# A change to a kernel

A Trainium2 kernel in Tile. Each change is traced through the code before it is run; then its result is given, and at the end why.

## The inputs

From the reference program:

~~~python
kernel_name = 'mk_adaln_d2_jaxref_r8_7e34f6'
~~~

The reference program's inputs, by name, type and shape:

~~~text
L0_attn_x: float32 [8, 256, 128]
L0_attn_W_qkv: float32 [128, 384]
L0_attn_b_qkv: float32 [384]
L0_attn_W_out: float32 [128, 128]
L0_attn_b_out: float32 [128]
L0_ffn_Wfc_s: float32 [128, 512]
L0_ffn_bfc_s: float32 [512]
L0_ffn_Wproj_s: float32 [512, 128]
L0_ffn_bproj_s: float32 [128]
L0_ffn_Wr: float32 [128, 8]
L0_ffn_Wfc: float32 [8, 128, 512]
L0_ffn_bfc: float32 [8, 512]
L0_ffn_Wproj: float32 [8, 512, 128]
L0_ffn_bproj: float32 [8, 128]
L0_c: float32 [8, 128]
L0_wmod: float32 [128, 768]
L1_attn_w_q: float32 [16, 64, 128]
L1_attn_w_k: float32 [16, 64, 128]
L1_attn_w_v: float32 [16, 64, 128]
L1_attn_w_o: float32 [128, 1024]
L1_ffn_gate_w: float32 [128, 16]
L1_ffn_gate_b: float32 [16]
L1_ffn_shared_wg: float32 [128, 64]
L1_ffn_shared_wu: float32 [128, 64]
L1_ffn_shared_wd: float32 [64, 128]
L1_ffn_experts_wg: float32 [16, 128, 64]
L1_ffn_experts_wu: float32 [16, 128, 64]
L1_ffn_experts_wd: float32 [16, 64, 128]
L1_c: float32 [8, 128]
L1_wmod: float32 [128, 768]
~~~

## The kernel

This version passes the check below. Parts that the changes do not touch are left out, as marked.

~~~python
import math
from contextlib import ExitStack
import concourse.bass as bass
import concourse.tile as tile
from concourse import mybir
from concourse.masks import make_causal_mask, make_identity
from concourse._compat import with_exitstack
F32 = mybir.dt.float32
BF16 = mybir.dt.bfloat16
I32 = mybir.dt.int32
AF = mybir.ActivationFunctionType
ALU = mybir.AluOpType
AX = mybir.AxisListType
P = 128
B, S = 8, 256
NT = B * S
TW = 512
NW = NT // TW
NTT = NT // P
# ... lines 20 to 22 left out
E0, FC = 8, 4
E1, I1 = 16, 64
EPS = 1e-5
# ... lines 26 to 33 left out
def general_path(ctx: ExitStack, tc: tile.TileContext, i: dict, out: bass.AP):
    nc = tc.nc
    const = ctx.enter_context(tc.tile_pool(name="const", bufs=1))
    w1p = ctx.enter_context(tc.tile_pool(name="w1", bufs=1))
    xp = ctx.enter_context(tc.tile_pool(name="x", bufs=1))
    lnp = ctx.enter_context(tc.tile_pool(name="ln", bufs=2))
    small = ctx.enter_context(tc.tile_pool(name="small", bufs=4))
    ps = ctx.enter_context(tc.tile_pool(name="ps", bufs=1, space=bass.MemoryType.PSUM))
    def ps_a(shape, name):
        return ps.tile(shape, F32, tag="a", bufs=3, name=name)
    def ps_b(shape, name):
        return ps.tile(shape, F32, tag="b", bufs=2, name=name)
    def ps_c(shape, name):
        return ps.tile(shape, F32, tag="c", bufs=1, name=name)
    def ps_d(shape, name):
        return ps.tile(shape, F32, tag="d", bufs=2, name=name)
# ... lines 50 to 69 left out
    w0p = l0.enter_context(tc.tile_pool(name="w0", bufs=1))
# ... lines 71 to 73 left out
    wout = load(w0p, "wout", nc.gpsimd)
# ... lines 75 to 81 left out
    eps = const.tile([P, 1], F32, name="eps")
# ... lines 83 to 106 left out
    def modulation(n):
        sc = small.tile([P, B], F32, tag="sc", name=f"sc{n}")
        nc.scalar.activation(sc, cT[n], AF.Silu)
        mp = ps_c([P, 6, B], f"mp{n}")
        for k in range(6):
            nc.tensor.matmul(out=mp[:, k, :], lhsT=wmod[n][:, bass.ts(k, P)], rhs=sc, start=True, stop=True)
        md = const.tile([P, 6, B], F32, tag=f"md{n}", name=f"md{n}")
        nc.vector.tensor_copy(md, mp)
        for k in (1, 4):
            nc.vector.tensor_scalar_add(md[:, k, :], md[:, k, :], 1.0)
        for k in (2, 5):
            neg = small.tile([P, B], F32, tag="neg", name=f"neg{n}{k}")
            sign = small.tile([P, B], F32, tag="sign", name=f"sign{n}{k}")
            g = md[:, k, :]
            nc.vector.tensor_scalar(neg, g, -1.0, None, ALU.mult)
            nc.vector.tensor_scalar(sign, g, 0.0, 2.0, ALU.is_ge, ALU.mult)
            nc.vector.tensor_tensor(neg, neg, g, ALU.max)
            nc.vector.tensor_scalar(neg, neg, 0.25, None, ALU.max)
            nc.vector.scalar_tensor_tensor(g, sign, -1.0, neg, ALU.add, ALU.mult)
        return md
    md = [modulation(n) for n in range(2)]
    def layernorm(w, m, ks, kc, tag):
        nt = TW // P
# ... lines 130 to 133 left out
        mv = small.tile([P, nt, 2], F32, tag="mv", name=f"mv{tag}")
# ... lines 135 to 137 left out
        rstd = small.tile([P, nt, 1], F32, tag="rstd", name=f"rstd{tag}")
# ... lines 139 to 154 left out
    def attention(pool, dh, project, scores, finish, layer):
# ... lines 156 to 175 left out
        def stage_transpose(b, g, part):
# ... lines 177 to 181 left out
            pt = pool.tile([P, 4, P], F32, tag="pt", bufs=3, name=f"pt{tag}")
            evacuate(pt, tp)
            state["pt", b, g, part] = pt
        def stage_values(b, g, part):
            pt = state.pop(("pt", b, g, part))
# ... lines 187 to 234 left out
    def top2_weights(pool, p, ne, tag):
        shape = [P, NTT, ne]
        rk = rank[:, E1 - ne :].unsqueeze(1).to_broadcast(shape)
        work = pool.tile(shape, F32, tag="tw", name=f"tw{tag}")
        eq = pool.tile(shape, F32, tag="teq", name=f"teq{tag}")
        sel = pool.tile(shape, F32, tag="tsel", name=f"tsel{tag}")
        best = [pool.tile([P, NTT, 1], F32, tag=f"tb{k}", name=f"tb{k}{tag}") for k in range(2)]
# ... lines 242 to 258 left out
    def router_logits(wr, ne, tag):
        lg = ps_c([P, NTT, ne], f"lg{tag}")
# ... lines 261 to 264 left out
    def gate_rows(pool, gates, tag):
        nt, ne = gates.shape[1], gates.shape[2]
# ... lines 267 to 274 left out
    with tc.tile_pool(name="at0", bufs=2) as ap0:
# ... lines 276 to 304 left out
        def finish0(b, osb):
# ... lines 306 to 308 left out
            aT = ap0.tile([P, S], F32, tag="aT", name=f"aT0_{b}")
# ... lines 310 to 314 left out
            xb = batch_cols(x, b)
# ... lines 316 to 321 left out
    with tc.tile_pool(name="ff0", bufs=2) as fp0, tc.tile_pool(name="rt0", bufs=1) as rp0:
        lg = router_logits(l0_wr, E0, "0")
        shape = [P, NTT, E0]
        pr = rp0.tile(shape, F32, name="pr0")
        red = rp0.tile([P, NTT, 1], F32, name="red0")
# ... lines 327 to 332 left out
        gates0 = top2_weights(rp0, pr, E0, "0")
# ... lines 334 to 346 left out
        def ffn0_project(w, e, hs, gb):
# ... lines 348 to 357 left out
            if e == E0:
                for j in range(TW // S):
                    b = w * (TW // S) + j
                    xb = batch_cols(x, b)
# ... lines 362 to 374 left out
    with tc.tile_pool(name="at1", bufs=2) as ap1:
# ... lines 376 to 416 left out
        def finish1(b, osb):
            aT = ap1.tile([P, NC1, S], F32, tag="aT", name=f"aT1_{b}")
# ... lines 419 to 428 left out
            xb = batch_cols(x, b)
# ... lines 430 to 433 left out
    with tc.tile_pool(name="ff1", bufs=3) as fp1, tc.tile_pool(name="rt1", bufs=1) as rp1:
        lg = router_logits(w1["gate_w"], E1, "1")
        pr = rp1.tile([P, NTT, E1], F32, name="pr1")
# ... lines 437 to 439 left out
        NP = E1 // 2
# ... lines 441 to 455 left out
        def ffn1_project(w, p, a):
# ... lines 457 to 460 left out
            if p == NP:
                t = fp1.tile([P, TW], F32, tag="t", name=f"tf1_{w}")
                nc.vector.tensor_tensor(t, h[w], outs[w], ALU.add)
                for j in range(TW // S):
                    b = w * (TW // S) + j
                    xb = batch_cols(x, b)
# ... lines 467 to 469 left out
                ot = ps_b([P, TW // P, P], f"ot_{w}")
# ... lines 471 to 482 left out
def fast_path(ctx: ExitStack, tc: tile.TileContext, i: dict, out: bass.AP, bad: bass.AP):
    nc = tc.nc
    const = ctx.enter_context(tc.tile_pool(name="const", bufs=1))
    w1p = ctx.enter_context(tc.tile_pool(name="w1", bufs=1))
    xp = ctx.enter_context(tc.tile_pool(name="x", bufs=1))
    lnp = ctx.enter_context(tc.tile_pool(name="ln", bufs=2))
    small = ctx.enter_context(tc.tile_pool(name="small", bufs=4))
# ... lines 490 to 493 left out
    w0p = l0.enter_context(tc.tile_pool(name="w0", bufs=1))
    ap0 = l0.enter_context(tc.tile_pool(name="at0", bufs=2))
    pp_scope = ExitStack()
    pp = pp_scope.enter_context(tc.tile_pool(name="ps0", bufs=2, space=bass.MemoryType.PSUM))
    def ps_ln(shape, name):
        return pp.tile(shape, F32, tag="p", name=name)
# ... lines 500 to 503 left out
    TT = TW // P
# ... lines 505 to 516 left out
    wout = load(w0p, "wout", nc.sync)
# ... lines 518 to 521 left out
    g12 = xp.tile([P, NTT, 2], F32, name="g12")
# ... lines 523 to 525 left out
    eps = const.tile([P, 1], F32, name="eps")
# ... lines 527 to 530 left out
    allb = const.tile([P, P], BF16, name="allb")
# ... lines 532 to 549 left out
    before = const.tile([P, P], BF16, name="before")
# ... lines 551 to 573 left out
    GB, GA, SB, CB, BG, SA, CA = range(7)
# ... lines 575 to 579 left out
    def modulation(n):
        mp = ps_ln([P, 7, B], f"mp{n}")
        for k, what in enumerate((SA, CA, GA, SB, CB, GB)):
            nc.tensor.matmul(
                out=mp[:, what, :], lhsT=wmod[n][:, bass.ts(k, P)], rhs=silu_c[n], start=True, stop=True
            )
        m = md[n]
        nc.vector.tensor_copy(m[:, SA:, :], mp[:, SA:, :])
        nc.vector.tensor_scalar_add(m[:, CA, :], m[:, CA, :], 1.0)
        nc.vector.tensor_copy(m[:, 0:BG, :], mp[:, 0:BG, :])
    def finish_modulation(n):
        m = md[n]
        nc.vector.tensor_scalar_add(m[:, CB, :], m[:, CB, :], 1.0)
        for k in (GA, GB):
            neg = small.tile([P, B], F32, tag="neg", name=f"neg{n}{k}")
            sign = small.tile([P, B], F32, tag="sign", name=f"sign{n}{k}")
            g = m[:, k, :]
            nc.vector.tensor_scalar(neg, g, -1.0, None, ALU.mult)
            nc.vector.tensor_scalar(sign, g, 0.0, 2.0, ALU.is_ge, ALU.mult)
            nc.vector.tensor_tensor(neg, neg, g, ALU.max)
            nc.vector.tensor_scalar(neg, neg, 0.25, None, ALU.max)
            nc.vector.scalar_tensor_tensor(g, sign, -1.0, neg, ALU.add, ALU.mult)
        nc.vector.tensor_scalar(m[:, BG, :], m[:, GA, :], bout, None, ALU.mult)
    def rows_of(n, m):
        rp = ps_ln([7 * B, P], f"mr{n}")
        nc.tensor.transpose(rp, m.rearrange("p k b -> p (k b)"), ident)
        rows = small.tile([7 * B, P], F32, tag="mrows", bufs=2, name=f"mrows{n}")
        nc.vector.tensor_copy(rows, rp)
        rd = dram.tile([7, B, P], F32, name=f"mrd{n}")
        nc.sync.dma_start(out=rd.rearrange("k b p -> (k b) p"), in_=rows)
        return rd
    def spread(t, rd, first, n):
        nc.sync.dma_start(
            out=t.rearrange("p k b c -> p (k b c)"),
            in_=rd[first : first + n].rearrange("k b c -> (k b c)").partition_broadcast(P),
        )
    mdb0 = w0p.tile([P, 4, B, P], F32, name="mdb0")
    def layernorm_steps(w, m, ks, kc, tag, ps_, tokens=None):
        measure, normalise, modulate = layernorm_parts(w, m, ks, kc, tag, ps_, tokens)
# ... lines 619 to 622 left out
    def layernorm_parts(w, m, ks, kc, tag, ps_, tokens=None, tiles=range(TT)):
        kept = []
        nt = len(tiles)
        by_power = tag.startswith(('0', '1a0'))
        def measure():
            st = small.tile([P, nt, 6], F32, tag="st", name=f"st{tag}")
            mv = small.tile([P, nt, 2], F32, tag="mv", name=f"mv{tag}")
            for k, j in enumerate(tiles):
                nc.vector.bn_stats(st[:, k, :], x[w][:, j, :])
            for k in range(nt):
# ... lines 633 to 639 stand in the diff
            rstd, mv = kept.pop(), kept.pop()
            if not by_power:
                nc.scalar.activation(rstd, mv[:, :, 1:2], AF.Sqrt, bias=eps)
                nc.vector.reciprocal(rstd, rstd)
            xn = lnp.tile([P, nt, P], F32, tag="xn", name=f"xn{tag}")
            for k, j in enumerate(tiles):
                nc.vector.tensor_scalar(
                    xn[:, k, :], x[w][:, j, :], mv[:, k, 0:1], rstd[:, k, :], ALU.subtract, ALU.mult
                )
            kept.append(xn)
        def modulate():
# ... lines 651 to 660 left out
            if tokens:
                tokens(w, xn)
        return [measure, normalise, modulate]
    def of_batches(rows, w):
        return rows[:, bass.ts(w, 2), :].unsqueeze(2).to_broadcast([P, 2, 2, P])
# ... lines 666 to 670 left out
    def batch_cols(tiles, b):
        return tiles[b * S // TW][:, bass.ds(b * S % TW, S)]
    def batch_tokens(b):
        return x[b // 2][:, bass.ts(b % 2, 2), :]
    def judge(r):
        g = good[:, 0 : r.shape[1]]
        nc.vector.scalar_tensor_tensor(g, r, R_MIN, g, ALU.is_ge, ALU.mult)
        nc.vector.scalar_tensor_tensor(g, r, R_MAX, g, ALU.is_le, ALU.mult)
    def causal(pt):
        nc.gpsimd.affine_select(
            out=pt, in_=pt, compare_op=ALU.is_ge, fill=0.0, base=0,
            pattern=[[0, pt.shape[1]], [1, P]], channel_multiplier=-1,
        )
# ... lines 684 to 686 left out
                scores(*units[n])
                also(n)
            if n >= lag:
                values(*units[n - lag])
# ... lines 691 to 697 stand in the diff
        work = pool.tile(shape, F32, tag="tw", name=f"tw{tag}")
        eq = pool.tile(shape, F32, tag="teq", name=f"teq{tag}")
        top = pool.tile([P, shape[1], 1], F32, tag="ttop", name=f"ttop{tag}")
        for k in range(2):
            src = p if k == 0 else work
            nc.vector.tensor_reduce(best[:, :, k : k + 1], src, AX.X, ALU.max)
            nc.vector.tensor_tensor(eq, src, best[:, :, k : k + 1].to_broadcast(shape), ALU.is_equal)
            nc.vector.tensor_tensor(eq, eq, rk, ALU.mult)
# ... lines 706 to 712 stand in the diff
            self.pool, self.tag, self.ne, self.nt, self.nd = pool, tag, ne, nt, nd
            self.cap = cap = nt * P
            self.placed = 0
            f32 = lambda shape, name: pool.tile(shape, F32, name=f"{name}{tag}")
            self.s12 = f32([P, nt, 2, ne], "s12")
            self.slot = f32([P, nt, 2], "slot")
            self.region = f32([P, ne], "region")
            self.seen = pool.tile([P, nt + 1, ne], BF16, name=f"seen{tag}")
            self.yidx = pool.tile([P, nt, 2], I32, name=f"yidx{tag}")
            self.rowi = pool.tile([P, nd], I32, name=f"rowi{tag}")
            self.widx = pool.tile([P, nd], I32, name=f"widx{tag}")
            self.xs = dram.tile([ne * cap, P], F32, name=f"xs{tag}")
# ... lines 725 to 730 stand in the diff
            m = zero.shape[1]
            self.fill = nc.sync.dma_start(
                out=self.xs.rearrange("(p a) c -> p (a c)", p=P).rearrange("p (n m) -> p n m", m=m),
                in_=zero.unsqueeze(1).to_broadcast([P, self.ne * self.cap // m, m]),
            ).ins
            self.scatters = []
        def place(self, *args):
            for _ in self.place_steps(*args):
                pass
        def place_steps(self, first, nt, tokens, ps_):
            n = self.n = self.placed
            self.placed += 1
# ... lines 743 to 757 stand in the diff
            nc.vector.tensor_tensor(pick, s, at.unsqueeze(2).to_broadcast([P, nt, 2, ne]), ALU.mult)
            slot = self.slot[:, bass.ds(first, nt)]
            nc.vector.tensor_reduce(slot, pick, AX.X, ALU.add)
            idx = self.tmp([P, nt, 2], "idx", I32)
# ... lines 762 to 772 stand in the diff
            if len(self.scatters) + 1 < 2 * self.nt:
                if self.scatters:
                    tc.declare_no_dep(ins, group=group, reason="different rows")
                    tc.add_manual_dep(ins, self.fill.name, WAIT, reason="rows are cleared first")
# ... lines 777 to 781 left out
        def tables(self, *args):
            for _ in self.tables_steps(*args):
                pass
        def tables_steps(self, ps_, rows):
            ne, nd, cap = self.ne, self.nd, self.cap
            self.n = "t"
            once = lambda shape, name: self.tmp(shape, name, bufs=1)
            cnt = ps_([P, ne], f"cnt{self.tag}")
            nc.tensor.matmul(out=cnt, lhsT=allb, rhs=self.seen[:, self.nt, :], start=True, stop=True)
# ... lines 791 to 793 left out
            more = once([P, ne, nm], "more")
            nc.vector.tensor_tensor(
                more, cnt.unsqueeze(2).to_broadcast([P, ne, nm]), steps.unsqueeze(1).to_broadcast([P, ne, nm]),
                ALU.is_gt,
            )
            nmore = once([P, ne, 1], "nmore")
            nc.vector.tensor_reduce(nmore, more, AX.X, ALU.add)
            first = once([P, ne, 1], "first")
# ... lines 802 to 813 left out
            nc.vector.tensor_tensor(
                on_, tiles.unsqueeze(2).to_broadcast([P, nd, ne]), first_r.to_broadcast([P, nd, ne]), ALU.is_ge
            )
            expert = once([P, nd, 1], "expert")
            nc.vector.tensor_reduce(expert, on_, AX.X, ALU.add)
            nc.vector.tensor_tensor(on_, on_, begin.to_broadcast([P, nd, ne]), ALU.mult)
            row = once([P, nd, 1], "row")
            nc.vector.tensor_reduce(row, on_, AX.X, ALU.max)
# ... lines 822 to 825 left out
            nc.vector.tensor_scalar(self.rowi, rown, float(P), float(ne * cap - P), ALU.add, ALU.min)
            wnum = -float(P)
            if rows:
# ... lines 829 to 833 left out
            yield
            nt = self.s12.shape[1]
            shape = [P, nt, 2, ne]
            picks = once(shape, "picks")
            q = once([P, nt, 2], "q")
            s12, slot = self.s12, self.slot
            nc.vector.tensor_tensor(
# ... lines 841 to 846 stand in the diff
            nc.vector.tensor_scalar(jump, jump, float((ne - 1) * P), None, ALU.add)
# ... lines 848 to 853 stand in the diff
            nc.vector.tensor_tensor(far, far, jumps, ALU.mult)
            nc.vector.tensor_tensor(slot, slot, far, ALU.add)
            nc.vector.scalar_tensor_tensor(slot, q, float(P) / cap, slot, ALU.mult, ALU.add)
            nc.vector.tensor_copy(self.yidx, slot)
        def row_starts(self, d, n):
            _, starts = nc.values_load_multi_w_load_instructions(
                self.rowi[0:1, d : d + n], engines=[mybir.EngineType.SP], min_val=0,
                max_val=self.ne * self.cap - P,
# ... lines 862 to 864 left out
        def load_rows(self, xg, d, r=None):
            r = self.row_starts(d, 1)[0] if r is None else r
            nc.sync.dma_start(out=xg, in_=self.xs[bass.ds(r, P), :])
        def load_weights(self, wt, packed, d):
            nc.gpsimd.indirect_dma_start(
                out=wt, out_offset=None, in_=packed,
                in_offset=bass.IndirectOffsetOnAxis(ap=self.widx[:, d : d + 1], axis=0),
            )
        def gather(self, yg, j):
            for k in range(2):
                nc.gpsimd.indirect_dma_start(
                    out=yg[:, k, :], out_offset=None, in_=self.ys[:, :],
                    in_offset=bass.IndirectOffsetOnAxis(ap=self.yidx[:, j, k : k + 1], axis=0),
                )
    measure, normalise, modulate = layernorm_parts(0, md[0], SA, CA, "0a0", ps_ln)
# ... lines 880 to 888 left out
    SPANS0 = ((0, 2), (2, 2), (4, 2), (6, 1), (7, 1))
    most = xp.tile([P, 1], F32, name="most")
    st0 = {}
    def project0(b):
# ... lines 893 to 899 left out
        for j in range(4):
            nc.scalar.activation(
                qm[:, j, :], qk[:, 0, :], AF.Identity, bias=jb[:, j : j + 1], scale=jm[:, j : j + 1]
            )
        st0["qk", b] = qm, k
    def project_v0(b):
        hb = batch_cols(h, b)
        vp = ps_ln([P, 2, P], f"vp0_{b}")
# ... lines 908 to 911 left out
        nc.vector.tensor_tensor(
            vm[b % 3].rearrange("p k a (m c) -> p k (a m) c", m=2)[:, :, :, 0:D0],
            vp.rearrange("p k (h d) -> p k h d", d=D0),
            bv.rearrange("p (h d) -> p h d", d=D0).unsqueeze(1).to_broadcast([P, 2, H, D0]), ALU.add,
        )
    def scores0(b, u, between):
        qm, k = st0["qk", b]
        pt = ap0.tile([P, 4, 512], F32, tag="pt", bufs=4, name=f"pt0_{b}_{u}")
        cols = bass.ts(u // 2, P)
        for half in range(2):
            sc = pp.tile([P, 2, 512], F32, tag="s", name=f"sc0_{b}_{u}_{half}")
            for n in range(2):
                r = bass.ts(2 * half + n, 32)
                rhs = qm[r, bass.ts(u, 2), :] if u < 2 else qm[r, :, P:]
                nc.tensor.matmul(
                    out=sc[:, n, :].rearrange("p (a q) -> p a q", q=rhs.shape[2]), lhsT=k[r, cols], rhs=rhs,
# ... lines 928 to 938 stand in the diff
    def values0(b, u):
        v = vm[b % 3]
        pt = st0.pop(("pt", b, u))
        if u == 0:
            st0["o", b] = pp.tile([P, 2, S], F32, tag="o", name=f"o0_{b}")
        o = st0["o", b]
        for n in range(2 if u < 2 else 4):
            j = 2 * u + n if u < 2 else n
            for g in range(4):
                q = bass.ds(0, S) if u < 2 else bass.ds(P, P)
                nc.tensor.matmul(
                    out=o[bass.ts(g, 32), j // 2, q], lhsT=v[:, u // 2, 2 * g + j // 2, bass.ds(24 * (j % 2), 32)],
                    rhs=pt[:, g, bass.ts(n, S if u < 2 else P)],
                    start=(u == 0 and n == 0), stop=(u == 2 and n == 3), skip_group_check=True,
                )
    def normalise0(b):
        o = st0.pop(("o", b))
        ot = ap0.tile([P, 2, S // 32, 32], F32, tag="ot", bufs=1, name=f"ot0_{b}")
        nc.vector.transpose(ot.rearrange("p s k c -> p (s k c)"), o.rearrange("p s q -> p (s q)"))
        r = rs0[:, b]
        nc.vector.reciprocal(r, ot[:, :, :, 16:18])
        at = ap0.tile([P, S // 32, 2, 2, D0], F32, tag="t", name=f"at0_{b}")
        for s in range(2):
            nc.vector.tensor_tensor(
                at[:, :, s], ot[:, s, :, 0:16].rearrange("p k (m d) -> p k m d", m=2),
                r[:, s].unsqueeze(3).to_broadcast([P, S // 32, 2, D0]), ALU.mult,
            )
        aT = ap0.tile([P, S], F32, tag="aT", name=f"aT0_{b}")
        nc.vector.transpose(aT, at.rearrange("p k s m d -> p (k s m d)"))
        st0["aT", b] = aT
    def add_bias(w):
        nc.vector.tensor_tensor(by_batch(x[w]), by_batch(x[w]), of_batches(mdb0[:, BG - 1], w), ALU.add)
    def finish0(b):
        aT = st0.pop(("aT", b))
        xb = batch_tokens(b)
# ... lines 974 to 983 stand in the diff
    def norm0(bs):
        kept = []
        name = f"0b{bs[0]}"
        def tokens():
            ht = tokens0[bs] = ap0.tile([P, 2 * bs[1], P], F32, tag="ht", bufs=2, name=f"ht{name}")
            nc.gpsimd.tensor_tensor(by_batch(ht), by_batch(kept[0]), rows_of_span(mdb0[:, CB - 1], bs), ALU.mult)
            nc.gpsimd.tensor_tensor(by_batch(ht), by_batch(ht), rows_of_span(mdb0[:, SB - 1], bs), ALU.add)
        first = 2 * (bs[0] % 2)
        return [
            *layernorm_parts(
                bs[0] // 2, md[0], SB, CB, name, ps_ln, lambda w, xn: kept.append(xn),
                range(first, first + 2 * bs[1]),
            ),
            tokens,
        ]
    def route0(bs):
        nt = 2 * bs[1]
        first = 2 * bs[0]
        ts = bass.ds(first, nt)
        name = f"0_{bs[0]}"
        shape = [P, nt, E0]
        lg = ps_ln(shape, f"lg{name}")
# ... lines 1006 to 1035 stand in the diff
            for k in range(2):
                c = 2 * half + k
                nc.tensor.matmul(out=hp[:, k, :], lhsT=wsh[:, bass.ts(c, P)], rhs=h[w], start=True, stop=True)
            for k in range(2):
                c = 2 * half + k
# ... lines 1041 to 1052 stand in the diff
            for c in range(FC):
                nc.tensor.matmul(
                    out=y[:, j, :], lhsT=hs[:, c, bass.ts(j, P)], rhs=wsh[:, bass.ds(WF + c * P, P)],
# ... lines 1056 to 1061 stand in the diff
        if w == 2:
            yield
        nc.vector.tensor_tensor(x[w], x[w], t, ALU.add)
    NTI = E0 + (2 * NT - 2) // P
    places = (("vm0", 1), ("vm1", 1), ("vm2", 1), ("qm", 2), ("qm", 2))
    tl = {}
    def fetch_weights0(n):
        tag, bufs = places[n % 5]
        wt = tl["w", n] = ap0.tile([P, WPK], F32, tag=tag, bufs=bufs, name=f"wt_{n}")
        if n < E0:
            nc.sync.dma_start(out=wt, in_=i["wpk"][bass.ts(n, P), :])
        else:
            z0.load_weights(wt, i["wpk"], n - E0)
    def fetch_rows0(n):
        xg = tl["x", n] = ap0.tile([P, P], F32, tag="xg", bufs=6, name=f"xg_{n}")
        if n < E0:
            if n < len(wst):
                tl["w", n] = wst[n]
            nc.sync.dma_start(out=xg, in_=z0.xs[bass.ds(n * z0.cap, P), :])
        else:
            z0.load_rows(xg, n - E0)
    def turn0(n):
        xT_ps = ps_ln([P, P], f"xT_{n}")
        nc.tensor.transpose(xT_ps, tl.pop(("x", n)), ident)
        xT = tl["xT", n] = ap0.tile([P, P], F32, tag="xT", bufs=2, name=f"xTs_{n}")
        nc.vector.tensor_copy(xT, xT_ps)
    def hidden0(n):
        xT, wt = tl.pop(("xT", n)), tl["w", n]
        hp = pp.tile([P, FC, P], F32, tag="s", name=f"hp_{n}")
        hs = tl["hs", n] = ap0.tile([P, FC, P], F32, tag="hst", bufs=3, name=f"hst_{n}")
# ... lines 1092 to 1095 left out
    def tile_project0(n):
        hs, wt = tl.pop(("hs", n)), tl.pop(("w", n))
        y = pp.tile([P, P], F32, tag="o", name=f"yt_{n}")
        for c in range(FC):
# ... lines 1100 to 1106 stand in the diff
    def gather0(pool, b, j):
        if j == 0:
            tl["yg", b] = pool.tile([P, 2, 2, P], F32, tag="yg", bufs=3, name=f"yg_{b}")
        z0.gather(tl["yg", b][:, j], 2 * b + j)
    def combine0(pool, b):
        yg = tl.pop(("yg", b))
        t = pool.tile([P, 2, P], F32, tag="t", name=f"tc_{b}")
        for j in range(2):
            g = g12[:, 2 * b + j, :]
            nc.vector.tensor_scalar(t[:, j, :], yg[:, j, 0, :], g[:, 0:1], None, ALU.mult)
            nc.vector.scalar_tensor_tensor(t[:, j, :], yg[:, j, 1, :], g[:, 1:2], t[:, j, :], ALU.mult, ALU.add)
        nc.vector.tensor_tensor(t, t, gb0[:, b : b + 1, :].to_broadcast([P, 2, P]), ALU.mult)
        xb = batch_tokens(b)
        nc.vector.tensor_tensor(xb, xb, t, ALU.add)
    early, ends, behind = {}, {}, {}
    def at(n, *steps):
        early.setdefault(n, []).extend(steps)
    def at_end(n, *steps):
        ends.setdefault(n, []).extend(steps)
    def at_head(n, head, step):
        behind.setdefault(n, {}).setdefault(head, []).append(step)
    def one(steps):
# ... lines 1129 to 1137 stand in the diff
        n = 6 * w - 6
        at_end(n, measure)
        at(n + 1, normalise)
        at_end(n + 3, modulate)
        at_end(n + 8, lambda w=w: add_bias(w))
    for b in range(B - 1):
        at_end(3 * b + 4, lambda b=b: normalise0(b))
        if b < B - 2:
            at(3 * b + 6, lambda b=b: finish0(b))
        else:
            at_end(3 * b + 5, lambda b=b: finish0(b))
    ways = {}
    for bs in SPANS0[:3]:
        n = 3 * sum(bs) + 3
        measure, normalise, modulate, tokens = norm0(bs)
        go = ways[bs] = one(route0(bs))
        at(n, measure)
        at_end(n, normalise)
# ... lines 1156 to 1168 stand in the diff
    clear_vm(1)
    other_constants()
    zero = ap0.tile([P, 512], F32, tag="hst", bufs=3, name="zero")
    nc.gpsimd.memset(zero, 0.0)
    clear_vm(2)
    z0 = Sorted(xp, "0", E0, NTT, (2 * NT - 2) // P)
    z1 = Sorted(xp, "1", E1, 3 * TT, ND1)
    gates = ap0.tile([P, NTT, 32], F32, bufs=1, name="gates")
    rs0 = ap0.tile([P, B, 2, S // 32, 2], F32, bufs=1, name="rs0")
    wst = []
    def set_up():
        rd0 = rows_of(0, md[0])
        spread(mdb0, rd0, GA, 4)
        spread(gb0.unsqueeze(1), rd0, GB, 1)
# ... lines 1183 to 1187 left out
        z0.clear(zero)
        z1.clear(zero)
        for e in range(E0 - 3):
            wst.append(ap0.tile([P, WPK], F32, bufs=1, name=f"wst{e}"))
            nc.sync.dma_start(out=wst[e], in_=i["wpk"][bass.ts(e, P), :])
        nc.gpsimd.memset(gates, 0.0)
        nc.gpsimd.memset(gates[:, :, E0 : E0 + 1], 1.0)
# ... lines 1195 to 1205 left out
        if n > 1:
            values0(*divmod(n - 2, 3))
        for step in ends.pop(n, ()):
            step()
# ... lines 1210 to 1267 stand in the diff
        if n + 1 < NTI:
            turn0(n + 1)
        if n < NTI:
# ... lines 1271 to 1278 stand in the diff
        gather0(ap0, 0, j)
    shared_hidden0(3)
    shared_project0(3)
    combine0(ap0, 0)
    for step in layernorm_parts(0, md[1], SA, CA, "1a0", ps_ln, tiles=range(2)):
        step()
    one(shared_add0(3))()
# ... lines 1286 to 1288 left out
    lp = l1.enter_context(tc.tile_pool(name="l1", bufs=2))
# ... lines 1290 to 1295 left out
    gates1 = lp.tile([P, TT, E1], F32, bufs=1, name="gates1")
    last12 = lp.tile([P, TT, 2, E1], F32, bufs=1, name="last12")
    on = lp.tile([P, 4, 32], F32, bufs=1, name="on")
# ... lines 1299 to 1314 left out
    def project_v1(b, u):
        hb = batch_cols(h, b)
        half, j = divmod(u, 2)
        if j == 0:
            st1["v", b, half] = lp.tile([P, 2, 512], F32, tag="v", bufs=3, name=f"v1_{b}_{half}")
# ... lines 1320 to 1325 left out
    def scores1(b, u, between):
        q, k = st1.pop(("q", b, u)), st1.pop(("k", b, u))
        for m in range(2):
            c = 2 * u + m
            sc = pp.tile([P, 2, 512], F32, tag="s", name=f"sc1_{b}_{c}")
            pt = lp.tile([P, 2, 384], F32, tag="pt", bufs=4, name=f"pt1_{b}_{c}")
# ... lines 1332 to 1382 left out
    def normalise1(b, u):
        aT = st1["ou", b]
        nc.vector.tensor_tensor(aT[:, :, u, :], aT[:, :, u, :], st1["rb", b][:, :, u, :], ALU.mult)
    def spread_last():
        aT = st1["ou", B - 1]
# ... lines 1388 to 1395 left out
    def finish1(b):
        aT = st1.pop(("ou", b))
        shape = [P, 2, P]
# ... lines 1399 to 1405 left out
        xb = batch_tokens(b)
# ... lines 1407 to 1411 left out
    tokens1 = {}
    def norm1(bs):
        kept = []
        name = f"{bs[0]}_{bs[1]}"
        def tokens():
            ht = tokens1[bs] = lp.tile([P, 2 * bs[1], P], F32, tag="ht", name=f"ht1_{name}")
            nc.gpsimd.tensor_tensor(by_batch(ht), by_batch(kept[0]), rows_of_span(mdb1[:, CB], bs), ALU.mult)
            nc.gpsimd.tensor_tensor(by_batch(ht), by_batch(ht), rows_of_span(mdb1[:, SB], bs), ALU.add)
# ... lines 1420 to 1423 left out
        return [
# ... lines 1425 to 1428 left out
            tokens, add_h,
        ]
    def route1(bs):
        nt = 2 * bs[1]
        t = bass.ds(2 * bs[0], nt)
        name = f"1_{bs[0]}"
        shape = [P, nt, E1]
        lg = ps_ln(shape, f"lg{name}")
        for j in range(nt):
            c = bass.ts(2 * (bs[0] % 2) + j, P)
            nc.tensor.matmul(out=lg[:, j, :], lhsT=h[bs[0] // 2][:, c], rhs=w1["gate_w"], start=True, stop=True)
        p = lp.tile(shape, F32, tag="pr", name=f"p{name}")
        nc.vector.tensor_tensor(p, lg, gate_b.unsqueeze(1).to_broadcast(shape), ALU.add)
        nc.scalar.activation(p, p, AF.Exp, scale=-1.0)
        yield
        nc.vector.tensor_scalar(p, p, 1.0, None, ALU.add)
        nc.vector.reciprocal(p, p)
        sparse = bs[0] < 2 * LAST
        part = bass.ds(2 * (bs[0] % 2), nt)
        s = z1.s12[:, t] if sparse else last12[:, part]
        g = g12_1[:, t]
        yield from top2_steps(lp, p, s, g, name)
        yield
        red = lp.tile([P, nt, 1], F32, tag="red", name=f"red{name}")
        nc.vector.tensor_tensor(red, g[:, :, 0:1], g[:, :, 1:2], ALU.add)
        nc.vector.reciprocal(red, red)
# ... lines 1455 to 1461 stand in the diff
    NQ = (E1 + ND1) // 4
    starts = []
    def fetch_rows1(m):
        xg = sq["x", m] = lp.tile([P, 4, P], F32, tag="xg", bufs=4, name=f"xg1_{m}")
        if m < E1 // 4:
            nc.sync.dma_start(
                out=xg, in_=z1.xs.rearrange("(e r) c -> r e c", r=z1.cap)[0:P, bass.ts(m, 4), :]
            )
        else:
            for t in range(4):
                z1.load_rows(xg[:, t, :], 4 * m + t - E1, starts.pop(0))
    def find_rows1(m):
        starts.extend(z1.row_starts(4 * m - E1, 4))
    def fetch_weights1(m):
        tag, n = {4: ("wt", 2), 5: ("wt", 2), 9: ("rb", 1)}.get(m, ("v", 3))
        wt = sq["w", m] = lp.tile([P, 4, WD1], F32, tag=tag, bufs=n, name=f"wt1_{m}")
        for t in range(4):
            d = 4 * m + t - E1
            if t == 0:
                _, rs = nc.values_load_multi_w_load_instructions(
                    z1.widx[0:1, d : d + 4], engines=[mybir.EngineType.SP], min_val=0, max_val=(E1 - 1) * P,
                    skip_runtime_bounds_check_because="an expert's number, 128 times",
                )
            nc.sync.dma_start(out=wt[:, t, :], in_=i["wpk1"][bass.ds(rs[t], P), :])
    def weights1(m, t):
        rows = bass.ts(t % 2, I1)
        if m < E1 // 4:
# ... lines 1489 to 1529 left out
    NP = E1 // 2
# ... lines 1531 to 1534 left out
    def gate_rows(k):
# ... lines 1536 to 1543 left out
        for half in range(2):
            if k == 0:
                gp1[half] = lp.tile([P, NP // 2, 2, S], F32, tag="ou", name=f"gp_{half}")
# ... lines 1547 to 1605 left out
            sums[w] = lp.tile([P, TT, P], F32, tag="ht", name=f"tc1_{w}")
# ... lines 1607 to 1638 left out
    for j in range(2):
        at_head(0, 1 + 2 * j, lambda j=j: gather(2, j))
        at_head(1, 1 + 2 * j, lambda j=j: gather(3, j))
    at_end(1, lambda: combine(2))
    at_end(2, lambda: combine(3))
    for w in range(1, NW):
        n = 8 * w
        if w > 1:
            for k in range(4):
                at_head(n - 13 + k, 3, lambda w=w, k=k: gather(2 * w + k // 2, k % 2))
            at_end(n - 9, lambda w=w: combine(2 * w))
            at_end(n - 8, lambda w=w: combine(2 * w + 1))
        measure, normalise, modulate = first_norm(w)
        n -= 7 if w > 1 else 6
        at_end(n, measure)
        at(n + 1, normalise)
        at_end(n + 1, modulate)
    for b in range(B - 1):
        n = 4 * b + 6 if b < B - 2 else N - 1
        at(n, *[lambda b=b, u=u: normalise1(b, u) for u in range(4)])
        at_end(n, lambda b=b: finish1(b))
    for bs in ((0, 2), (2, 2), (4, 1), (5, 1)):
        n = 4 * sum(bs) + 2
        measure, normalise, modulate, tokens, add = norm1(bs)
        go = one(route1(bs))
        at_end(n, measure)
        at(n + 1, normalise)
        at_end(n + 1, modulate, tokens)
# ... lines 1667 to 1677 stand in the diff
    at_end(29, tables, lambda: fetch_weights1(4), lambda: fetch_weights1(5))
    at_end(30, *[lambda m=m: fetch_rows1(m) for m in range(4)], *[lambda m=m: find_rows1(m) for m in range(4, NQ)],
          lambda: fetch_weights1(6))
    for n in range(N):
# ... lines 1682 to 1702 left out
    go6, go7 = (one(route1((b, 1))) for b in (B - 2, B - 1))
# ... lines 1704 to 1711 left out
    project_tiles(0)
    fetch_weights1(7)
    turn1(3)
    project_tiles(1)
# ... lines 1716 to 1722 stand in the diff
    hidden1(4)
    turn1(5)
    norms[0][1]()
    turn1(6)
# ... lines 1727 to 1730 left out
    go6()
# ... lines 1732 to 1737 left out
    go6()
# ... lines 1739 to 1744 left out
    go6()
# ... lines 1746 to 1814 left out
def adaln_two_layers(tc: tile.TileContext, i: dict, out: bass.AP):
    nc = tc.nc
    with tc.tile_pool(name="flag", bufs=1) as fp:
# ... lines 1818 to 1895 left out
~~~

## The check

Each version is built for the chip and then run in the instruction-level simulator with its race detector on. The run must end, and the outputs must be finite and agree with the reference within bounds. A version can fail by a data race, a semaphore race, a deadlock, NaN or inf, wrong values, a read of memory that it has not written, or a refusal by the build. The simulator fills memory that was never written with NaN and refuses most reads of bytes that still belong to an earlier tile. Tile gives a tile its slot at its first write; tiles of one tag take their slots in the order in which the code first writes them, while other ready work may be reordered; a deadlock over slots is found when the kernel is built.

## Change 1, to the kernel above

~~~diff
--- before.py
+++ after.py
@@ -633,7 +633,7 @@
                 nc.vector.bn_aggr(mv[:, k, :], st[:, k, :])
             rstd = small.tile([P, nt, 1], F32, tag="rstd", name=f"rstd{tag}")
             if by_power:
-                nc.gpsimd.tensor_tensor(rstd, mv[:, :, 1:2], eps.unsqueeze(1).to_broadcast([P, nt, 1]), ALU.add)
+                nc.vector.tensor_scalar(rstd, mv[:, :, 1:2], EPS, None, ALU.add)
                 nc.gpsimd.tensor_tensor(rstd, rstd, minus_half.unsqueeze(1).to_broadcast([P, nt, 1]), ALU.pow)
             kept.extend((mv, rstd))
         def normalise():
@@ -691,7 +691,7 @@
     def top2(*args):
         for step in top2_steps(*args):
             pass
-    def top2_steps(pool, p, s12, best, tag):
+    def top2_steps(pool, p, s12, best, tag, out_of_it=-4.0):
         shape = list(p.shape)
         ne = shape[2]
         rk = rank[:, E1 - ne :].unsqueeze(1).to_broadcast(shape)
@@ -706,7 +706,7 @@
             nc.vector.tensor_reduce(top, eq, AX.X, ALU.max)
             nc.vector.tensor_tensor(s12[:, :, k, :], rk, top.to_broadcast(shape), ALU.is_equal)
             if k == 0:
-                nc.vector.scalar_tensor_tensor(work, s12[:, :, 0, :], -4.0, p, ALU.mult, ALU.add)
+                nc.vector.scalar_tensor_tensor(work, s12[:, :, 0, :], out_of_it, p, ALU.mult, ALU.add)
                 yield
     class Sorted:
         def __init__(self, pool, tag, ne, nt, nd):
@@ -725,6 +725,9 @@
             self.ys = dram.tile([(ne + nd) * P, P], F32, name=f"ys{tag}")
             nc.gpsimd.tensor_scalar(self.region, num[:, :ne], float(cap), 0.0, ALU.mult, ALU.add)
             nc.gpsimd.memset(self.seen[:, 0, :], 0.0)
+            self.marks = [pool.tile([P, 7, ne], BF16, name=f"marks{tag}{n}") for n in range(E1 // ne)]
+            for t in self.marks:
+                nc.gpsimd.memset(t[:, 0:3, :], 0.0)
         def tmp(self, shape, name, dt=F32, bufs=2):
             return self.pool.tile(shape, dt, tag=name, bufs=bufs, name=f"{name}{self.tag}_{self.n}")
         def clear(self, zero):
@@ -743,15 +746,19 @@
             ne = self.ne
             shape = [P, nt, ne]
             s = self.s12[:, bass.ds(first, nt)]
-            m = self.tmp(shape, "m", BF16)
+            mz = self.marks[n % len(self.marks)]
+            m = mz[:, 3 : 3 + nt, :]
             nc.vector.tensor_tensor(m, s[:, :, 0, :], s[:, :, 1, :], ALU.add)
-            seen = self.seen[:, first : first + nt + 1, :]
-            for j in range(nt):
-                nc.gpsimd.tensor_tensor(seen[:, j + 1, :], seen[:, j, :], m[:, j, :], ALU.add)
+            seen = self.seen[:, first, :]
+            more = self.tmp([P, ne], "mall")
+            nc.vector.tensor_reduce(more, m.rearrange("p j e -> p e j"), AX.X, ALU.add)
+            nc.vector.tensor_tensor(self.seen[:, first + nt, :], seen, more, ALU.add)
             yield
             rk = ps_(shape, f"rk{self.tag}_{n}")
             nc.tensor.matmul(out=rk, lhsT=before, rhs=m, start=True, stop=False)
-            nc.tensor.matmul(out=rk, lhsT=allb, rhs=seen[:, 0:nt, :], start=False, stop=True)
+            for k in range(1, nt):
+                nc.tensor.matmul(out=rk, lhsT=allb, rhs=mz[:, 3 - k : 3 - k + nt, :], start=False, stop=False)
+            nc.tensor.matmul(out=rk, lhsT=allb, rhs=seen.unsqueeze(1).to_broadcast(shape), start=False, stop=True)
             at = self.tmp(shape, "at")
             nc.vector.tensor_tensor(at, rk, self.region.unsqueeze(1).to_broadcast(shape), ALU.add)
             pick = self.tmp([P, nt, 2, ne], "pick")
@@ -762,11 +769,10 @@
             nc.vector.tensor_copy(idx, slot)
             for j in range(nt):
                 for k in range(2):
-                    if j or k:
-                        yield
+                    yield
                     self.apart(nc.gpsimd.indirect_dma_start(
                         out=self.xs[:, :], out_offset=bass.IndirectOffsetOnAxis(ap=idx[:, j, k : k + 1], axis=0),
-                        in_=tokens[:, j, :], in_offset=None,
+                        in_=tokens()[:, j, :], in_offset=None,
                     ).ins)
         def apart(self, ins):
             group = f"scatters{self.tag}"
@@ -841,6 +847,7 @@
                 picks, s12, self.region.unsqueeze(1).unsqueeze(1).to_broadcast(shape), ALU.mult
             )
             nc.vector.tensor_reduce(q, picks, AX.X, ALU.add)
+            yield
             jump = once([P, 1, ne], "jump")
             nc.vector.tensor_scalar(jump, self.region.unsqueeze(1), -float(P) / cap, None, ALU.mult)
             nc.vector.scalar_tensor_tensor(jump, first_r, float(P), jump, ALU.mult, ALU.add)
@@ -848,6 +855,7 @@
             nc.vector.tensor_tensor(picks, s12, jump.unsqueeze(1).to_broadcast(shape), ALU.mult)
             jumps = once([P, nt, 2], "jumps")
             nc.vector.tensor_reduce(jumps, picks, AX.X, ALU.add)
+            yield
             nc.vector.tensor_tensor(slot, slot, q, ALU.subtract)
             far = once([P, nt, 2], "far")
             nc.vector.tensor_scalar(far, slot, float(P), None, ALU.is_ge)
@@ -928,11 +936,12 @@
                     start=True, stop=True,
                 )
             nc.scalar.activation(pt[:, bass.ts(half, 2), :], sc, AF.Exp)
-            w = pt[:, bass.ts(half, 2), :].rearrange("p g q -> p (g q)")
-            if u < 2:
-                causal(w.rearrange("p (a q) -> p a q", q=S)[:, :, 0:P])
-            else:
-                causal(w.rearrange("p (a q) -> p a q", q=P))
+            if (b, u) == (B - 1, 2):
+                causal(pt[:, bass.ts(half, 2), :].rearrange("p g (a q) -> p (g a) q", q=P))
+            elif half == 1 and u == 2:
+                causal(pt.rearrange("p g (a q) -> p (g a) q", q=P))
+            elif half == 1:
+                causal(pt.rearrange("p g (a q) -> p (g a) q", q=S)[:, :, 0:P])
             for step in between.get(half, ()):
                 step()
         st0["pt", b, u] = pt
@@ -974,10 +983,13 @@
         shape = [P, 2, P]
         y = ps_ln(shape, f"y0_{b}")
         for j in range(2):
-            nc.tensor.matmul(out=y[:, j, :], lhsT=aT[:, bass.ts(j, P)], rhs=wout, start=True, stop=True)
-        t = ap0.tile(shape, F32, tag="t", name=f"t0_{b}")
-        nc.vector.tensor_tensor(t, y, mdb0[:, GA - 1, b : b + 1, :].to_broadcast(shape), ALU.mult)
-        nc.vector.tensor_tensor(xb, xb, t, ALU.add)
+            nc.tensor.matmul(
+                out=y[:, j, :], lhsT=aT[:, bass.ts(j, P)], rhs=mdb0[:, GA - 1, b, :], start=True, stop=True
+            )
+        nc.vector.tensor_tensor(xb, xb, y, ALU.add)
+    def scale_wout():
+        rows = mdb0[:, GA - 1]
+        nc.gpsimd.tensor_tensor(rows, rows, wout.unsqueeze(1).to_broadcast([P, B, P]), ALU.mult)
     def rows_of_span(rows, bs):
         return rows[:, bass.ds(*bs), :].unsqueeze(2).to_broadcast([P, bs[1], 2, P])
     tokens0 = {}
@@ -1006,30 +1018,27 @@
         for j in range(nt):
             c = bass.ts((first + j) % TT, P)
             nc.tensor.matmul(out=lg[:, j, :], lhsT=h[bs[0] // 2][:, c], rhs=wr, start=True, stop=True)
-        p = ap0.tile(shape, F32, tag="pr", name=f"p{name}")
-        red = ap0.tile([P, nt, 1], F32, tag="red", name=f"red{name}")
-        nc.vector.tensor_reduce(red, lg, AX.X, ALU.max)
-        nc.vector.tensor_tensor(p, lg, red.to_broadcast(shape), ALU.subtract)
-        nc.scalar.activation(p, p, AF.Exp)
+        s = z0.s12[:, ts]
+        yield from top2_steps(ap0, lg, s, g12[:, ts], name, -1e30)
+        yield from z0.place_steps(first, nt, lambda: tokens0[bs], ps_ln)
+    def gates0(first, nt):
+        ts = bass.ds(first, nt)
+        g = g12[:, ts]
+        name = f"g0_{first}"
+        th = ap0.tile([P, nt, 1], F32, tag="red", name=f"th{name}")
+        nc.vector.tensor_tensor(th, g[:, :, 0:1], g[:, :, 1:2], ALU.subtract)
+        nc.scalar.activation(th, th, AF.Tanh, scale=0.5)
         yield
-        s = z0.s12[:, ts]
-        g = g12[:, ts]
-        yield from top2_steps(ap0, p, s, g, name)
-        yield from z0.place_steps(first, nt, tokens0[bs], ps_ln)
-    def gates0(bs):
-        nt = 2 * bs[1]
-        ts = bass.ds(2 * bs[0], nt)
-        g = g12[:, ts]
-        name = f"g0_{bs[0]}"
-        red = ap0.tile([P, nt, 1], F32, tag="red", name=f"red{name}")
-        nc.vector.tensor_tensor(red, g[:, :, 0:1], g[:, :, 1:2], ALU.add)
-        nc.vector.reciprocal(red, red)
-        nc.vector.tensor_tensor(g, g, red.to_broadcast([P, nt, 2]), ALU.mult)
-        pick = ap0.tile([P, nt, 2, E0], F32, tag="pickg", name=f"pick{name}")
+        nc.vector.tensor_scalar(g[:, :, 0:1], th, 0.5, 0.5, ALU.mult, ALU.add)
+        nc.vector.tensor_scalar(g[:, :, 1:2], th, -0.5, 0.5, ALU.mult, ALU.add)
+        pick = ap0.tile([P, nt, 2, E0], F32, tag="pickg", bufs=1, name=f"pick{name}")
         nc.vector.tensor_tensor(pick, z0.s12[:, ts], g.unsqueeze(3).to_broadcast([P, nt, 2, E0]), ALU.mult)
         nc.vector.tensor_tensor(gates[:, ts, 0:E0], pick[:, :, 0, :], pick[:, :, 1, :], ALU.add)
     hid0 = {}
     def shared_hidden0(w):
+        for _ in shared_hidden_steps0(w):
+            pass
+    def shared_hidden_steps0(w):
         hs = hid0[w] = ap0.tile([P, FC, TW], F32, tag="pt", bufs=4, name=f"hs0_{w}")
         for half in range(FC // 2):
             hp = pp.tile([P, 2, TW], F32, tag="s", name=f"hp0_{w}_{half}")
@@ -1041,12 +1050,16 @@
                 nc.scalar.activation(
                     hs[:, c, :], hp[:, k, :], AF.Gelu_apprx_tanh, bias=wsh[:, WB + c : WB + c + 1]
                 )
+            yield
     def turn_gates0(w):
         gp = ps_ln([P, P], f"gp0_{w}")
         nc.tensor.transpose(gp, gates[:, bass.ts(w, TT), :].rearrange("p j e -> p (j e)"), ident)
         gT = hid0["g", w] = ap0.tile([P, P], F32, tag="gT", bufs=2, name=f"gT0_{w}")
         nc.vector.tensor_copy(gT, gp)
     def shared_project0(w):
+        for _ in shared_project_steps0(w):
+            pass
+    def shared_project_steps0(w):
         hs, gT = hid0.pop(w), hid0.pop(("g", w))
         y = hid0["y", w] = pp.tile([P, TT, P], F32, tag="o", name=f"ysh_{w}")
         for j in range(TT):
@@ -1056,6 +1069,7 @@
                     start=(c == 0), stop=False,
                 )
             nc.tensor.matmul(out=y[:, j, :], lhsT=gT, rhs=bp32[:, j, :], start=False, stop=True)
+            yield
     def shared_add0(w):
         t = ap0.tile([P, TT, P], F32, tag="hst", bufs=3, name=f"sh_{w}")
         nc.vector.tensor_tensor(by_batch(t), by_batch(hid0.pop(("y", w))), of_batches(gb0, w), ALU.mult)
@@ -1100,7 +1114,7 @@
             nc.tensor.matmul(
                 out=y, lhsT=hs[:, c, :], rhs=wt[:, bass.ds(WF + c * P, P)], start=(c == 0), stop=(c == FC - 1)
             )
-        tag, bufs = (("aT", 2), ("ot", 1))[n % 2]
+        tag, bufs = (("aT", 2), ("k", 2))[n % 2]
         ysb = ap0.tile([P, P], F32, tag=tag, bufs=bufs, name=f"ysb_{n}")
         nc.vector.tensor_copy(ysb, y)
         nc.sync.dma_start(out=z0.ys[bass.ts(n, P), :], in_=ysb)
@@ -1129,9 +1143,13 @@
         return lambda: next(steps, None)
     def apart_on_gpsimd():
         nc.gpsimd.memset(most, P - 0.5)
+    def scatter(go, times):
+        for _ in range(times):
+            apart_on_gpsimd()
+            go()
     N0 = 3 * B
-    at_end(3, lambda: add_bias(0), lambda: modulation(1))
-    at_end(4, lambda: finish_modulation(1))
+    at_end(3, lambda: modulation(1))
+    at_end(4, lambda: finish_modulation(1), lambda: add_bias(0), lambda: scale_wout())
     at_end(7, lambda: rd1.append(rows_of(1, md[1])))
     for w in range(1, NW):
         measure, normalise, modulate = layernorm_parts(w, md[0], SA, CA, f"0a{w}", ps_ln)
@@ -1156,13 +1174,15 @@
         at(n + 1, modulate, tokens)
         at_end(n + 1, go)
         at(n + 2, go)
-        at_end(n + 2, go)
         if bs[0] < 4:
-            at_end(n + 3, go)
-            for k in range(7):
-                at_head(n + 4 + k // 2, k % 2, go)
-            at(n + 5, lambda bs=bs: gates0(bs))
-            at_end(n + 7, lambda bs=bs: turn_gates0(bs[0] // 2))
+            at(n + 3, go)
+            for k, unit in enumerate((4, 4, 5, 5, 6, 7, 8, 8)):
+                at_head(n + unit, k % 2, go if k % 2 else lambda go=go: scatter(go, 1))
+        else:
+            at_end(n + 2, go)
+    first_gates, last_gates = one(gates0(0, 8)), one(gates0(8, 8))
+    at_end(20, first_gates)
+    at(22, first_gates)
     project0(0)
     project_v0(0)
     finish_modulation(0)
@@ -1210,58 +1230,66 @@
     go4 = ways[SPANS0[2]]
     norm6, norm7 = norm0(SPANS0[3]), norm0(SPANS0[4])
     go6, go7 = one(route0(SPANS0[3])), one(route0(SPANS0[4]))
-    def scatter(go, times):
-        for _ in range(times):
-            apart_on_gpsimd()
-            go()
+    hides = [one(shared_hidden_steps0(w)) for w in range(3)]
+    projects = [one(shared_project_steps0(w)) for w in range(3)]
     norm6[0]()
-    norm6[1]()
     values0(B - 1, 1)
     values0(B - 1, 2)
-    go4()
-    scatter(go4, 7)
+    norm6[1]()
+    scatter(go4, 3)
+    normalise0(B - 1)
     norm6[2]()
-    norm6[3]()
     for n in range(len(wst), E0):
         fetch_weights0(n)
-    go6()
-    normalise0(B - 1)
-    shared_hidden0(0)
-    go6()
+    hides[0]()
     finish0(B - 1)
     norm7[0]()
     go6()
+    turn_gates0(0)
+    hides[0]()
     norm7[1]()
-    shared_project0(0)
+    go6()
+    projects[0]()
     norm7[2]()
+    norm6[3]()
+    scatter(go4, 2)
+    projects[0]()
+    go7()
+    go6()
+    scatter(go4, 3)
     norm7[3]()
-    go6()
-    scatter(go6, 3)
+    projects[0]()
+    projects[0]()
     go7()
-    shared_hidden0(1)
+    scatter(go6, 4)
+    hides[1]()
     go7()
+    scatter(go7, 4)
+    turn_gates0(1)
+    hides[1]()
     one(shared_add0(0))()
-    go7()
-    shared_hidden0(2)
-    go7()
-    scatter(go7, 3)
     for n in range(6):
         fetch_rows0(n)
-    for bs in SPANS0[2:]:
-        gates0(bs)
-    shared_project0(1)
-    turn_gates0(2)
     tables = one(z0.tables_steps(ps_ln, True))
+    for _ in range(4):
+        projects[1]()
     tables()
     for n in range(E0, E0 + 2):
         fetch_weights0(n)
+    last_gates()
+    hides[2]()
+    last_gates()
+    hides[2]()
+    turn_gates0(2)
     one(shared_add0(1))()
-    judge(rs0.rearrange("p b s k m -> p (b s k m)"))
-    turn_gates0(3)
-    shared_project0(2)
-    tables()
+    for _ in range(4):
+        projects[2]()
+    turn0(0)
     last_add = one(shared_add0(2))
-    turn0(0)
+    later = {
+        1: tables, 2: tables, 3: tables, 4: last_add, 5: last_add, 7: lambda: turn_gates0(3),
+        6: lambda: judge(rs0.rearrange("p b s k m -> p (b s k m)")),
+    }
     for n in range(NTI + 1):
         if n + 6 < NTI:
             fetch_rows0(n + 6)
@@ -1271,8 +1299,8 @@
             hidden0(n)
         if n:
             tile_project0(n - 1)
-        if n in (3, 5):
-            last_add()
+        if n in later:
+            later[n]()
         if len(wst) <= n - 1 and n + 4 < NTI:
             fetch_weights0(n + 4)
     for j in range(2):
@@ -1455,7 +1483,7 @@
         nc.vector.tensor_tensor(g, g, red.to_broadcast([P, nt, 2]), ALU.mult)
         if sparse:
             yield
-            yield from z1.place_steps(2 * bs[0], nt, tokens1[bs], ps_ln)
+            yield from z1.place_steps(2 * bs[0], nt, lambda: tokens1[bs], ps_ln)
         else:
             nc.vector.tensor_tensor(s, s, g.unsqueeze(3).to_broadcast([P, nt, 2, E1]), ALU.mult)
             nc.vector.tensor_tensor(gates1[:, part], s[:, :, 0, :], s[:, :, 1, :], ALU.add)
@@ -1667,11 +1695,11 @@
         at(n + 2, go)
         at_end(n + 2, go, go, go, go)
         at_end(n + 3, go)
-        for k in range(4 * bs[1] - 1):
+        for k in range(4 * bs[1]):
             if bs[0] < 5:
                 at_head(n + 4 + k // 2, 1 + 2 * (k % 2), go)
             else:
-                at_head(n + 4, 1 + k, go)
+                at_head(n + 4, k, go)
         if bs[0] < 5:
             at_end(n + 7, add)
     tables = one(z1.tables_steps(ps_ln, True))
@@ -1716,7 +1744,8 @@
     fetch_weights1(8)
     hidden1(2)
     turn1(4)
-    tables()
+    for _ in range(3):
+        tables()
     hidden1(3)
     norms[0][0]()
     project_tiles(2)
~~~

### Trace

**Step 1. Hunks in order.**
- `measure`: the eps add moves from GpSimd to VectorE with immediate `EPS`; `rstd`.
- `top2_steps`: new `out_of_it`, default -4.0.
- `Sorted.__init__`: BF16 `marks` [P,7,ne], two for ne=8, one for ne=16; rows 0:3 zeroed.
- `place_steps`: running counts replaced by one reduction and shifted matmuls; `yield` before every scatter; `tokens` becomes callable.
- `tables_steps`: two more yields.
- `scores0`: one `causal` for both halves, except (B-1,2).
- `finish0`, `scale_wout`: gate folded into wout inside `mdb0`.
- `route0`, `gates0`: top-2 on raw logits in PSUM, gates by Tanh; tag `pr` gone, `pickg` bufs 1.
- Shared FFN split into generators.
- `ysb` tag `ot` becomes `k`.
- `scatter` moved up; schedule, tail and `later` rewritten.
- Layer 1: lambda tokens, one more `go` per span, three `tables()`.

**Step 2. `rstd`.** `nc.vector.tensor_scalar(rstd, mv[:, :, 1:2], EPS, None, ALU.add)` writes [P,nt,1] from `bn_aggr` output. `EPS` is the module constant 1e-5. The pow on GpSimd reads it across engines, and Tile orders that.

**Step 3. Are the ranks in `place_steps` still right?** The old rank for tile j used `before` on m[j] plus `allb` on the count of all earlier tiles. The new code adds `mz[:, 3 - k : 3 - k + nt, :]` for k=1..nt-1. With nt=4, k=1 reads rows 2..5: zero, m0, m1, m2. k=2 reads rows 1..4: zero, zero, m0, m1. k=3 reads rows 0..3: three zeros, m0. Tile 3 therefore gets m2+m1+m0, plus `seen[first]`. With nt=2, k=1 reads rows 2,3. No row past 3+nt-1 is read, and rows 0:3 come from the memset, so no unwritten byte is read.

All these matmuls write the same full `rk`, the first with start=True. The PSUM page of the Trainium skill says that one clears the bits and the rest accumulate; `rk` is a whole tile, so no other group shares its bank.

**Step 4. Is `seen` defined wherever it is read?** Only boundaries are written: `self.seen[:, first + nt, :]`. For z0, first = 0,4,8,12,14 writes 4,8,12,14,16; reads are 0,4,8,12,14, and `tables` reads 16. For z1, firsts 0,4,8,10 write 4,8,10,12, and 12 is `self.nt`. Per-partition counts stay at 16 or below, exact in BF16; `more` is F32 by `tmp`'s default.

**Step 5. Could a mark be overwritten before its matmuls are traced?** z0 alternates two marks. Place 4 reuses `marks[0]` from place 2, whose matmuls run in go4's third call at unit 23, well before. z1 has one mark, and each span's sixth call comes at n+3 (13,21,25,29), before the next span's fifth at n+2 (20,24,28). Closed by those numbers.

**Step 6. Does every generator get its calls?** `route0` needs: call 1 logits and first max, call 2 second max and place start, call 3 ranks and `idx`, then 2·nt scatters. That is 11 for nt=4 and 7 for nt=2.
- (0,2), n=9: calls at end 10, at 11, at 12, then eight heads in units 13,13,14,14,15,16,17,17. Total 11.
- (2,2), n=15: same, ending in unit 23, the last of 24 units.
- (4,2), n=21: end 22, at 23, end 23; the tail gives 3+2+3 = 8. Total 11.
- go6: three calls plus `scatter(go6, 4)` = 7. go7: three plus 4 = 7.

All 32 scatters precede `fetch_rows0`, so the `2 * self.nt` count is met.

**Step 7. Tokens and slots.** Tag `ht` has two slots. The fourth tile, by `norm6[3]`, needs (2,2)'s scatters, which ended in unit 23. The fifth, by `norm7[3]`, needs (4,2)'s; `scatter(go4, 3)` stands above it. go6's scatters follow `norm6[3]`, go7's follow `norm7[3]`. Two `xn` tiles serve norm6 and norm7 with no third between. The third live `idx`, in go7's third call, follows go4's last scatter. No slot cycle appears.

**Step 8. Is `lg` legal and long-lived enough?** `top2_steps` reads PSUM `p` as one operand of a reduce, a `tensor_tensor` and a `scalar_tensor_tensor`. The PSUM page allows one PSUM tensor input per VectorE instruction; the others are SBUF. All reads of `p` come before the first yield, because k=1 reads `work`. Unselected entries get 0·(-1e30)+p = p, while the selected one becomes about -1e30, finite and below any logit.

**Step 9. Gates.** exp(a)/(exp(a)+exp(b)) = 0.5+0.5·tanh((a-b)/2), as `scale=0.5` and the two `tensor_scalar` lines give. First gates (tiles 0..7) run at end 20 and at 22; span (2,2) finished top-2 at 17. `last_gates` runs twice after go7's second call, before `turn_gates0(2)` and 3. `combine0` comes later.

**Step 10. Shared FFN.** Hides need two calls each and get two; projects need four each and get four. `projects[0]` starts after both `hides[0]` and `turn_gates0(0)`. `gT` 2 follows project 0, and 3 follows project 1. Is an `o` bank starved by `ysh_2` held until n=4? `yt` tiles can take the second slot until `last_add` frees it. In `hst`, at n=5, hst_4, `t` and hst_5 make three of three, and the project then frees one.

**Step 11. `finish0`.** GA-1 = 0 and `spread(mdb0, rd0, GA, 4)` fills GA,SB,CB,BG, so row 0 is the gate along output columns, and multiplying wout's columns equals scaling y. `scale_wout` is traced at end 4, the first `finish0` at 6. BG is a separate row. `y` is the only PSUM input of the add.

**Step 12. `causal`.** For u<2, [P,4,512] becomes [P,8,256] with 0:P kept; for u=2, [P,16,128]. Both equal the two old half calls, and values lag two units.

**Step 13. Tables and layer 1.** Two old steps become four: one plus `later` 1,2,3; z1 has one at 29 plus three. `route1` needs 6+4·bs[1] calls: 1+4+1 plus 4·bs[1]. Span (5,1) now uses head 0 at unit 30; the dispatch in `scores1` is left out. Whether tag `k` already exists lies in left-out lines of `project0`; space otherwise changes by a few hundred bytes.

**Step 14. Weighing.** No printed line yields a fault. Remaining exposure is head 0 in `scores1` and tag `k`, both unseen. The riskiest new access is the shifted read of `mz`, closed by `nc.gpsimd.memset(t[:, 0:3, :], 0.0)`. A pass is forecast.

Verdict before the run: it passes the check (chance of passing: 84 in 100).

### Result

The version passed the check. It also gave the right result on a Trainium2 chip.

## Why change 1 passed

A near version deadlocked:

~~~text
DeadlockException: Deadlock detected!
Tile ht0b7_1508 (needed by I-1509, InstTensorTensor from kernel.py::1002) is waiting for a slot of tag 'ht' of pool 'at0' (bufs=2); all of that tag's slots are held by ht0b4_1241, ht0b6_1469.
Tile idx0_4_1574 (needed by I-1575, InstTensorCopy from kernel.py::770) is waiting for a slot of tag 'idx' of pool 'x' (bufs=2); all of that tag's slots are held by idx0_2_1338, idx0_3_1506.
If the tiles on a line above must be live at the same time, raise bufs= for their tag or give some of them another tag.
  line 1922, in kernel: with tile.TileContext(nc) as tc:
~~~

From that version to this one (the hunks that bear on the fault; 6 others are left out):

~~~diff
--- before.py
+++ after.py
@@ -1258,9 +1257,9 @@
     go7()
     go6()
+    scatter(go4, 3)
     norm7[3]()
     projects[0]()
     projects[0]()
     go7()
-    scatter(go4, 3)
     scatter(go6, 4)
     hides[1]()
~~~

The tail could most easily have broken at tag `ht`, which has two slots. `norm7[3]` writes the fifth `ht` tile, so the third, read by go4's scatters through `tokens()[:, j, :]`, must be free by then. The passing version traces `scatter(go4, 3)`, go4's last three of eight scatters, just above `norm7[3]()`.

The near version traced `norm7[3]()` first and `scatter(go4, 3)` only after two `projects[0]()` calls and a `go7()`. Its message names that wait: `ht0b7_1508` needs a slot while `ht0b4_1241` and `ht0b6_1469` hold both. ht0b4 could be released only after scatters written later. The second line follows: `idx0_4_1574`, from go7's third call, waits on `idx0_2_1338` (go4) and `idx0_3_1506` (go6), which the same unissued scatters and go6's still read. Why no scatter could be moved ahead of the blocked `ht` write is not named; likely order on GpSimd, which issues both.

The deciding rule builds on the message and the slot rule stated under the check: a tile takes its slot at its first write, an older tile keeps its slot until its last use, and a use written behind that first write, on the same engine, cannot come ahead of it where the engine keeps the written order. The moved `scatter(go4, 3)` is the only difference printed between the two versions. The six hunks left out are not shown, and the message names none of change 1's other parts, such as the marks, the shifted matmuls or `scatter` at the heads.

The trace in hindsight. Step 7 decided it: the fifth `ht` tile, by `norm7[3]`, needs go4's scatters, and `scatter(go4, 3)` stands above it; the third `idx` follows go4's last scatter. Both tags are the ones in the message. Recounted: 11 calls per four-tile span and 7 for go6 and go7, 32 scatters, mark rows 2..5, 1..4 and 0..3, `seen` boundaries 4, 8, 12, 14, 16, and four `tables` steps all hold. Step 13 left the head-0 dispatch in `scores1` and tag `k` open as left-out lines; the pass settles that neither breaks the check or the chip result.

To carry over. When interleaved generator calls are rescheduled on engines that keep the written order, check for each tag with few slots that every remaining reader of the tile being displaced is written before the new tile's first write.
